# A change to a kernel

A Trainium2 kernel in Tile for eight cores. Each change is traced through the code before it is run; then its result is given, and at the end why.

## The inputs

From the reference program:

~~~python
kernel_name = 'mk_flamingo_gated_d2_seqx_r4_9e6c19'
~~~

The reference program's inputs, by name, type and shape, before any split over the cores:

~~~text
x: bfloat16 [4, 512, 256]
ctx_2048: bfloat16 [4, 512, 512]
g_xattn: bfloat16 [2]
g_ffn: bfloat16 [2]
L0_xattn_w_qkv: bfloat16 [768, 256]
L0_xattn_w_proj: bfloat16 [256, 256]
L0_xattn_b_proj: bfloat16 [256]
L0_ffn_Win: bfloat16 [256, 64]
L0_ffn_bin_: bfloat16 [64]
L0_ffn_W1: bfloat16 [64, 16]
L0_ffn_b1: bfloat16 [64, 16]
L0_ffn_W2: bfloat16 [64, 16]
L0_ffn_b2: bfloat16 [64]
L0_ffn_Wout: bfloat16 [64, 256]
L0_ffn_bout: bfloat16 [256]
L1_xattn_Wq: bfloat16 [256, 1024]
L1_xattn_Wkv: bfloat16 [512, 2048]
L1_xattn_null_kv: bfloat16 [2, 64]
L1_xattn_Wout: bfloat16 [1024, 256]
L1_xattn_ln_scale: bfloat16 [256]
L1_xattn_ln_bias: bfloat16 [256]
L1_ffn_Wg: bfloat16 [256, 8]
L1_ffn_bg: bfloat16 [8]
L1_ffn_W1: bfloat16 [8, 256, 1024]
L1_ffn_W2: bfloat16 [8, 1024, 256]
L1_ffn_W3: bfloat16 [8, 256, 1024]
~~~

## The kernel

This version passes the check below. Parts that the changes do not touch are left out, as marked.

~~~python
from contextlib import ExitStack
import concourse.bass as bass
import concourse.tile as tile
from concourse import mybir, masks
from concourse.dve_ops import TENSOR_MUL_SAT
BF = mybir.dt.bfloat16
F32 = mybir.dt.float32
FH = mybir.dt.float16
I32 = mybir.dt.int32
U32 = mybir.dt.uint32
ACT = mybir.ActivationFunctionType
ALU = mybir.AluOpType
AX = mybir.AxisListType
ET = mybir.EngineType
# ... lines 15 to 21 left out
def input_shard_spec():
    return {"x": (PAIR, None, None), "ctx_2048": (PAIR, None, None)}
def forward(tc, ins, mine, outer, psS, psO, psM, safe):
    nc = tc.nc
    DT = BF if safe else FH
    es = ExitStack()
    cst = es.enter_context(tc.sbuf_pool(name="cst", bufs=1))
    wk = es.enter_context(tc.sbuf_pool(name="wk", bufs=1))
    sm = es.enter_context(tc.sbuf_pool(name="sm", bufs=4))
    att_cm = tc.sbuf_pool(name="att", bufs=1)
    at = att_cm.__enter__()
    early_cm = tc.sbuf_pool(name="early", bufs=1, side="right")
# ... lines 34 to 46 stand in the diff
    half = pid % 2
    xv = ins["x"][0].rearrange("(n t p) d -> n p t d", n=2, p=128)
    xin = cst.tile([128, 4, 256], BF, name="xin")
    ctx = ea.tile([128, 4, 512], BF, name="ctx")
# ... lines 51 to 60 stand in the diff
    zc1 = cst.tile([128, 1], F32, name="zc1")
    dv.memset(zc1[:], 0.0)
    junk = cst.tile([128, 1], F32, name="junk")
    ac.activation(junk[:], zc1[:], ACT.Exp)
    wkv = ea.tile([128, 4, 2048], BF, name="wkv")
    for c0 in (0, 1024, 512, 1536):
        nc.sync.dma_start(out=wkv[:, :, c0:c0 + 512], in_=ins["L1_xattn_Wkv"].rearrange("(c p) f -> p c f", p=128)[:, :, c0:c0 + 512])
    def load(pool, name, shape, src, p0=None):
# ... lines 69 to 82 stand in the diff
    nc.sync.dma_start(out=nkc[0:64, :], in_=ins["L1_xattn_null_kv"][0].unsqueeze(1))
    nc.sync.dma_start(out=nkc[64:128, :], in_=ins["L1_xattn_null_kv"][0].unsqueeze(1))
    nvb = load(cst, "nvb", [16, 64], ins["L1_xattn_null_kv"][1].partition_broadcast(16))
    lns = load(ea, "lns", [128, 256], ins["L1_xattn_ln_scale"].partition_broadcast(128))
    lnb = load(ea, "lnb", [128, 256], ins["L1_xattn_ln_bias"].partition_broadcast(128))
    wg = load(cst, "wg", [128, 2, 8], ins["L1_ffn_Wg"].rearrange("(k p) e -> p k e", p=128))
    bgb = load(cst, "bgb", [128, 8], ins["L1_ffn_bg"].partition_broadcast(128))
    wo1 = load(cst, "wo1", [128, 8, 256], ins["L1_xattn_Wout"].rearrange("(k p) d -> p k d", p=128))
    W1, W3, W2 = [], [], []
    for e in range(8):
        W1.append(load(cst, f"mw1_{e}", [128, 2, 1024], ins["L1_ffn_W1"][e].rearrange("(k p) h -> p k h", p=128)))
        if e < 4:
            W3.append(load(cst, f"mw3_{e}", [128, 2, 1024], ins["L1_ffn_W3"][e].rearrange("(k p) h -> p k h", p=128)))
    vaug = at.tile([128, 8, 16, 32], BF, name="vaug")
    ident = cst.tile([128, 128], BF, name="ident")
# ... lines 98 to 117 stand in the diff
    iof = cst.tile([128, 256], BF, name="iof")
    io8 = cst.tile([128, 8], F32, name="io8")
    ios = cst.tile([128, 2], F32, name="ios")
    onesh = cst.tile([128, 128], FH, name="onesh")
    ltrih = cst.tile([128, 128], FH, name="ltrih")
    rk0 = cst.tile([128, 256], BF, name="rk0")
    rk1 = cst.tile([128, 128], BF, name="rk1")
    def late_consts():
        gp.iota(iof[:], [[1, 256]], base=0, channel_multiplier=0, allow_small_or_imprecise_dtypes=True)
        gp.iota(io8[:], [[1, 8]], base=0, channel_multiplier=0, allow_small_or_imprecise_dtypes=True)
        gp.iota(ios[:], [[256, 2]], base=1, channel_multiplier=2, allow_small_or_imprecise_dtypes=True)
        gp.iota(sel4[:], [[-32, 4]], base=0, channel_multiplier=1, allow_small_or_imprecise_dtypes=True)
        gp.tensor_scalar(sel4[:], sel4[:], 0.0, None, ALU.is_equal)
        gp.tensor_copy(onesh[:], ones[:])
        yield
        gp.affine_select(ltrih[:], onesh[:], [[1, 128]], ALU.is_gt, 0.0, base=0, channel_multiplier=-1)
        gp.tensor_tensor(rk1[:], ltrih[:], ltrih[:], ALU.add)
        gp.tensor_tensor(rk1[:], rk1[:], ident[:], ALU.add)
        yield
        gp.tensor_copy(rk0[:, 0:128], rk1[:])
        gp.tensor_scalar(rk0[:, 128:256], ones[:], 2.0, None, ALU.mult)
        yield
    def stats(src, eps):
        st = sm.tile([128, 6], F32, name="st")
        mv = sm.tile([128, 2], F32, name="mv")
        ve = sm.tile([128, 1], F32, name="ve")
        rs = sm.tile([128, 1], F32, name="rs")
        dv.bn_stats(st[:], src)
        dv.bn_aggr(mv[:], st[:])
# ... lines 147 to 268 stand in the diff
    k1T = at.tile([128, 8, 512], DT, name="k1T")
    v1 = at.tile([128, 4, 16, 65], DT, name="v1")
    nkb = cst.tile([128, 8, 16], BF, name="nkb")
# ... lines 272 to 288 stand in the diff
        gp.memset(nkb[:], 0.0)
        for t in range(8):
            gp.tensor_copy(nkb[0:64, t, 2 * t:2 * t + 1], nkc[0:64, :])
            gp.tensor_copy(nkb[64:128, t, 2 * t + 1:2 * t + 2], nkc[64:128, :])
        nvt = ea.tile([16, 16, 65], BF, name="nvt")
        gp.memset(nvt[:], 1.0)
        yield
        for h in range(16):
            gp.tensor_copy(nvt[:, h, 0:64], nvb[:])
        gp.affine_select(nvx[:], nvt[:], [[1, 16], [0, 65]], ALU.is_equal, 0.0, base=0, channel_multiplier=-1)
        yield
    if safe:
        idf = cst.tile([128, 128], F32, name="idf")
        dv.tensor_copy(idf[:], ident[:])
# ... lines 303 to 306 left out
        selh = cst.tile([128, 16], F32, name="selh")
        dv.tensor_tensor(selh[:], selc[:, 0, 0:16], selc[:, 1, 0:16], ALU.add)
        dv.tensor_tensor(selh[:], selh[:], selc[:, 2, 0:16], ALU.add)
        dv.tensor_tensor(selh[:], selh[:], selc[:, 3, 0:16], ALU.add)
        def neg_max_rows(mx, name):
            mp = cst.tile([128, 4, 32], F32, name="mp")
# ... lines 313 to 319 stand in the diff
            return mT
        def max0(qt):
            mx = cst.tile([128, 16], F32, name="mx0")
            for h in range(16):
                ft, g, eo = h // 8, (h % 8) // 2, h % 2
                S = psS.tile([128, 2, 512], F32, name="Sm", tag="s")
                q = qz[32 * g:32 * g + 32, ft, qt, eo, :]
                mm(S[:, 0, :], q, ctxT[32 * g:32 * g + 32, ft, :], start=True, stop=True)
                mm(S[:, 1, :], q, kT[32 * g:32 * g + 32, ft, :], start=True, stop=True)
# ... lines 329 to 335 stand in the diff
            dv.tensor_copy(nl[:], pn[:, 0:16])
            mx = cst.tile([128, 16], F32, name="mx1")
            for t in range(8):
                for o in range(2):
                    S = psS.tile([128, 2, 512], F32, name="Sm", tag="s")
                    mm(S[:, 0, :], q1[64 * o:64 * o + 64, t, :], k1T[64 * o:64 * o + 64, t, :], start=True, stop=True)
                    dv.tensor_reduce(mx[:, 2 * t + o:2 * t + o + 1], S[:, 0, :], AX.X, ALU.max)
# ... lines 343 to 349 left out
    def keys0(kt, ft):
        return ctxT[:, ft, 128 * kt:128 * kt + 128] if kt < 4 else kT[:, ft, 128 * (kt - 4):128 * (kt - 4) + 128]
    class Tile0:
        def __init__(s, qt, kp, f):
            s.qt, s.kp, s.f = qt, kp, f
        def scores(s):
            ft, g2 = s.f // 2, s.f % 2
            s.S = psS.tile([128, 2, 2, 256], F32, name="S", tag="s")
            for kk in range(2):
                for gi in range(2):
                    g = 2 * g2 + gi
                    mm(s.S[:, gi, kk, :], keys0(2 * s.kp + kk, ft)[32 * g:32 * g + 32, :],
                       qz[32 * g:32 * g + 32, ft, s.qt, :, :], start=True, stop=not safe, skip_group_check=safe)
                    if safe:
                        for eo in range(2):
                            h = 8 * ft + 2 * g + eo
                            mm(s.S[:, gi, kk, 128 * eo:128 * eo + 128], selh[32 * g:32 * g + 32, h:h + 1].to_broadcast([32, 128]),
                               M0[s.qt][32 * g:32 * g + 32, :], start=False, stop=(eo == 1), skip_group_check=True)
        def exp(s):
            s.P = at.tile([128, 2, 2, 2, 128], BF, name="P", tag="P", bufs=3)
            ac.activation(s.P[:].rearrange("p a b c d -> p (a b c d)"), s.S[:].rearrange("p a b c -> p (a b c)"), ACT.Exp, scale=0.25)
        def av(s):
            qt, kp, f = s.qt, s.kp, s.f
            if kp == 0 and f == 0:
                O0[qt] = psO.tile([128, 4, 128], F32, name="O0", tag="o")
                mm(O0[qt][:].rearrange("p a b -> p (a b)"), zrow[:, 0:128], zrow[:, 0:512], start=True, stop=False, skip_group_check=True)
            O = O0[qt]
            for kk in range(2):
                for j in range(4):
                    mm(O[32 * j:32 * j + 32, f, :], vaug[:, 2 * kp + kk, 4 * f + j, :], s.P[:, j // 2, kk, j % 2, :],
                       start=False, stop=(kp == 3 and f == 3 and kk == 1), skip_group_check=True)
            if kp == 3:
                if f == 0:
                    OnL0[qt] = wk.tile([128, 4, 128], FH, name="On", bufs=2)
                zs = wk.tile([128, 128], F32, name="zs", bufs=2)
                dv.stream_shuffle(zs[:], O[:, f, :], SHUF)
                dv.reciprocal(zr0[qt][:, f, :], zs[:])
                dv.tensor_tensor(OnL0[qt][:, f, :], O[:, f, :], zr0[qt][:, f, :], ALU.mult)
    O0 = {}
    O1 = {}
    class Tile1:
        def __init__(s, qt, t):
            s.qt, s.t = qt, t
        def scores(s):
            q1 = q1s[s.qt]
            s.S = psS.tile([128, 2, 4, 128], F32, name="S1", tag="s")
            for kt in range(4):
                for o in range(2):
                    mm(s.S[:, o, kt, :], k1T[64 * o:64 * o + 64, s.t, 128 * kt:128 * kt + 128], q1[64 * o:64 * o + 64, s.t, :],
                       start=True, stop=not safe, skip_group_check=safe)
                    if safe:
                        h = 2 * s.t + o
                        mm(s.S[:, o, kt, :], selh[64 * o:64 * o + 32, h:h + 1].to_broadcast([32, 128]), M1[s.qt][64 * o:64 * o + 32, :],
                           start=False, stop=True, skip_group_check=True)
# ... lines 404 to 410 stand in the diff
                    mm(pn[0:16, 0:128], idf[0:16, 0:16], M1[s.qt][0:16, :], start=False, stop=True, skip_group_check=True)
                pnT[s.qt] = wk.tile([16, 128], BF, name="pnT")
                ac.activation(pnT[s.qt][:], pn[0:16, 0:128], ACT.Exp, scale=0.125)
            s.P = at.tile([128, 2, 4, 128], BF, name="P1", tag="P", bufs=3)
            ac.activation(s.P[:].rearrange("p a b c -> p (a b c)"), s.S[:].rearrange("p a b c -> p (a b c)"), ACT.Exp, scale=0.125)
        def av(s):
            qt = s.qt
            if s.t == 0:
                OnL1[qt] = wk.tile([128, 16, 64], DT, name="On1")
            for o in range(2):
# ... lines 421 to 423 left out
                if h == a:
                    Ot = psO.tile([128, 512], F32, name="O1", tag="o")
                    O1[gi] = Ot
                    mm(Ot[:, 0:65 * (b - a)], pnT[qt][:], nvx[:, a:b, :], start=True, stop=False, skip_group_check=True)
                Ov = O1[gi][:, 0:65 * (b - a)].rearrange("p (h c) -> p h c", c=65)
                for kt in range(4):
                    mm(Ov[:, h - a, :], s.P[:, o, kt, :], v1[:, kt, h, :], start=False, stop=(h == b - 1 and kt == 3), skip_group_check=True)
                if h == b - 1:
# ... lines 432 to 435 left out
                    dv.tensor_tensor(OnL1[qt][:, a:b, :], Ov[:, :, 0:64], zr[:, 0:b - a].unsqueeze(2).to_broadcast([128, b - a, 64]), ALU.mult)
# ... lines 437 to 441 left out
    def out_transposes(qt, gi):
        if gi == 0:
            OTs[qt] = wk.tile([128, 8, 128], DT, name="OT")
        a, b = BATCH[gi]
        Onf = OnL1[qt][:].rearrange("p h d -> p (h d)")
        transpose_to(lambda p: dv.tensor_copy(OTs[qt][:, a:b, :], p), [Onf[:, 128 * k:128 * k + 128] for k in range(a, b)])
# ... lines 448 to 506 stand in the diff
        mm(pp[:, 0:256], OTs[qt][:, 7, :], wo1[:, 7, :], start=False, stop=True)
        mv, rs = stats(pp[:, 0:256], 1e-6)
        a1 = wk.tile([128, 256], F32, name="a1")
        dv.scalar_tensor_tensor(a1[:], pp[:, 0:256], mv[:, 0:1], gsc[:], ALU.subtract, ALU.mult)
        x3 = wk.tile([128, 256], F32, name="x3")
# ... lines 512 to 525 stand in the diff
        dv.tensor_tensor(lg[:], pl[:, 0:8], bgb[:], ALU.add)
        mx = sm.tile([128, 8], F32, name="mx")
        ix = sm.tile([128, 8], U32, name="ix")
        dv.max_with_indices(mx[:], ix[:], lg[:])
        ixf = sm.tile([128, 2], F32, name="ixf")
        dv.tensor_copy(ixf[:], ix[:, 0:2])
        oh1 = sm.tile([128, 8], F32, name="oh1")
        dv.tensor_scalar(oh1[:], io8[:], ixf[:, 0:1], None, ALU.is_equal)
        oh2 = sm.tile([128, 8], F32, name="oh2")
        dv.tensor_scalar(oh2[:], io8[:], ixf[:, 1:2], None, ALU.is_equal)
        M = sm.tile([128, 8], BF, name="M")
        dv.tensor_tensor(M[:], oh1[:], oh2[:], ALU.add)
# ... lines 538 to 540 left out
        ac.activation(th[:], dm[:], ACT.Tanh, scale=0.5)
        yield
        w1 = sm.tile([128, 1], F32, name="w1")
        dv.tensor_scalar(w1[:], th[:], 0.5, 0.5, ALU.mult, ALU.add)
        w2 = sm.tile([128, 1], F32, name="w2")
        dv.tensor_scalar(w2[:], th[:], -0.5, 0.5, ALU.mult, ALU.add)
        w8 = sm.tile([128, 8], F32, name="w8")
        dv.tensor_scalar(w8[:], oh1[:], w1[:], None, ALU.mult)
        dv.scalar_tensor_tensor(w8[:], oh2[:], w2[:], w8[:], ALU.mult, ALU.add)
        dv.scalar_tensor_tensor(x3b[:], X[:], tg[:, 3:4], x3[:], ALU.mult, ALU.add)
        T[qt] = (X, x3b, M, w8)
        yield
    def moe():
        mo = es.enter_context(tc.sbuf_pool(name="mo", bufs=1, reuse_waits="tile"))
        X, x3b, M, w8 = ([T[q][i] for q in range(2)] for i in range(4))
# ... lines 556 to 565 stand in the diff
        cn = sm.tile([1, 16], I32, name="cn")
        cf = sm.tile([1, 8], F32, name="cf")
        dv.tensor_scalar(cn[:, 0:8], pc[0:1, 0:8], 1.0, 256.0, ALU.max, ALU.min)
        dv.tensor_scalar(cf[:], pc[0:1, 0:8], 128.5, 255.0, ALU.is_gt, ALU.mult)
        dv.tensor_scalar(cn[:, 8:16], cf[:], 1.0, None, ALU.add)
        WHY = "clamped to 1..256 on the vector engine"
        def load_counts(ey, o):
            _, v = nc.values_load_multi_w_load_instructions(cn[0:1, o:o + 8], engines=(ey,), min_val=1, max_val=256,
                                                            skip_runtime_bounds_check_because=WHY)
            return v
        def set_shapes(eng, o, dims):
            for i in range(0, 8, 4):
                eng.move_shape([eng.shape_register(o + i + k) for k in range(4)], dims[i:i + 4])
        pos = sm.tile([128, 2, 8], F32, name="pos")
        sw = mo.tile([128, 2, 8, 256], BF, name="sw")
# ... lines 581 to 606 stand in the diff
            for a in range(2):
                dv.tensor_scalar(sTs[e][:, a, :], pp[:, 0:256], ios[:, a:a + 1], None, ALU.is_equal)
        def hidden(e, jg):
            rp, ra, rd1 = pe.shape_register(e), ac.shape_register(e), dv.shape_register(8 + e)
            H = psS.tile([128, 2, 2, 256], F32, name="H", tag="s")
            for a, W in enumerate((W1, W3)):
                for j in range(2):
                    c0 = 128 * (2 * jg + j)
                    for k in range(2):
                        mm(H[:, a, j, :].shape_from_register(rp), W[e][:, k, c0:c0 + 128], xsr[e % 3][:, k, :].shape_from_register(rp),
                           start=(j == 0 and k == 0), stop=(j == 1 and k == 1), skip_group_check=True)
            s1 = mo.tile([128, 2, 256], BF, name="s1", bufs=3)
            g = gts[(4 * e + jg) % 3]
            ac.activation(s1[:].shape_from_register(ra), H[:, 0].shape_from_register(ra), ACT.Silu)
            for j in range(2):
                dv.custom_op(TENSOR_MUL_SAT, out=g[:, j, :].shape_from_register(rd1), in0=s1[:, j, :].shape_from_register(rd1), in1=H[:, 1, j, :].shape_from_register(rd1), s0=BFMAX, s1=-BFMAX)
        def down(e, jg):
            if jg == 0:
                pys[e] = psO.tile([128, 2, 256], F32, name="py", tag="o")
            py, g = pys[e], gts[(4 * e + jg) % 3]
            r2 = pe.shape_register(8 + e)
            for j in range(2):
                w = W2[e][:, 2 * jg + j, :]
                mm(py[:, 0, :], g[:, j, 0:128], w, start=(jg == 0 and j == 0), stop=False, skip_group_check=True)
                mm(py[:, 1, :].shape_from_register(r2), g[:, j, 128:256], w.shape_from_register(r2),
                   start=False, stop=(jg == 3 and j == 1), skip_group_check=True)
            if jg == 3:
                ys[e] = mo.tile([128, 2, 256], BF, name="y", bufs=2)
                ac.copy(ys[e][:, 0, :], py[:, 0, :])
                ra2 = ac.shape_register(8 + e)
                ac.activation(ys[e][:, 1, :].shape_from_register(ra2), py[:, 1, :].shape_from_register(ra2), ACT.Copy)
        def scatter(e):
            r2 = pe.shape_register(8 + e)
            for a in range(2):
                for t in range(2):
                    o, r = po[:, t, :], ys[e][:, a, :]
# ... lines 643 to 652 stand in the diff
                if jg == 0 and e > 0:
                    down(e - 1, 3)
                elif jg > 0:
                    down(e, jg - 1)
                if jg == 1 and e < 7:
                    gather(e + 1)
                if jg == 2:
# ... lines 660 to 664 left out
        for t in range(2):
            dv.scalar_tensor_tensor(mine[:, t, :], po[:, t, :], tg[:, 3:4], x3b[t][:], ALU.mult, ALU.add)
# ... lines 667 to 670 left out
    def drain(g):
        for _ in g:
            pass
    def advance(g, k=1):
        for _ in range(k):
            next(g, None)
    gx, gw, gk, gn, gl = prep_x(), prep_w(), kv1(), nullprep(), late_consts()
    gm = [mid(0), mid(1)]
    gt = [tail(0), tail(1)]
    tiles = [Tile0(q, kp, f) for q in range(2) for kp in range(4) for f in range(4)] + [Tile1(q, t) for q in range(2) for t in range(8)]
    n = len(tiles)
    def open_late():
        early_cm.__exit__(None, None, None)
        la = es.enter_context(tc.sbuf_pool(name="late", bufs=1, side="right", reuse_waits="tile"))
        for e in range(8):
            if e >= 4:
                W3.append(load(la, f"mw3_{e}", [128, 2, 1024], ins["L1_ffn_W3"][e].rearrange("(k p) h -> p k h", p=128)))
            W2.append(load(la, f"mw2_{e}", [128, 8, 256], ins["L1_ffn_W2"][e].rearrange("(k p) d -> p k d", p=128)))
    if safe:
# ... lines 690 to 734 stand in the diff
    drain(gt[0])
# ... lines 736 to 742 stand in the diff
                mm(pz[:, c:c + 4], zr0[q][:, f, :], sel4[:], start=True, stop=True, skip_group_check=True)
        zk = cst.tile([128, 64], F32, name="zk")
        gp_ok = cst.tile([128, 64], F32, name="zok")
        dv.tensor_copy(zall[:, 32:64], pz[:, 0:32])
        gp.tensor_scalar(zk[:, 0:32], zall[:, 0:32], Z_LO, None, ALU.is_ge)
        gp.tensor_scalar(gp_ok[:, 0:32], zall[:, 0:32], Z_HI, None, ALU.is_le)
        gp.tensor_scalar(zk[:, 32:64], zall[:, 32:64], 1.0 / Z_HI, None, ALU.is_ge)
        gp.tensor_scalar(gp_ok[:, 32:64], zall[:, 32:64], 1.0 / Z_LO, None, ALU.is_le)
# ... lines 751 to 757 stand in the diff
    att_cm.__exit__(None, None, None)
    moe()
    es.close()
    return flag
def kernel(tc, ins, outs):
    nc = tc.nc
# ... lines 764 to 770 stand in the diff
            fv = nc.values_load(flag[0:1, 0:1], min_val=0, max_val=1)
            with tc.If(fv == 1):
                forward(tc, ins, mine, outer, psS, psO, psM, True)
        with tc.sbuf_pool(name="fin", bufs=1) as fin:
            every = fin.tile([128, 8, 2, 256], BF, name="every")
            ov = out.rearrange("b (h t p) d -> p (b h) t d", h=2, p=128)
# ... lines 777 to 782 left out
~~~

## The check

Each version is built for the chip and then run in the instruction-level simulator with its race detector on. The run must end, and the outputs must be finite and agree with the reference within bounds. A version can fail by a data race, a semaphore race, a deadlock, NaN or inf, wrong values, a read of memory that it has not written, or a refusal by the build. The simulator fills memory that was never written with NaN and refuses most reads of bytes that still belong to an earlier tile. Tile gives a tile its slot at its first write; tiles of one tag take their slots in the order in which the code first writes them, while other ready work may be reordered; a deadlock over slots is found when the kernel is built. The race detector takes semaphore waits and drains, with what follows from them, as order. Queue order serves between TensorE's matmuls and transposes, except in the row-tile case below; on another engine it does not order a compute instruction's write after an earlier compute instruction's read, whatever the distance. It also counts as data races, when nothing orders them, two engines on one PSUM bank and 32-partition quadrant, reads included; two matmuls from different row tiles of one tiling mode into one bank and quadrant; and two Pool instructions in which different Q7 cores both read or both write the same 16 partitions, the cores being counted from each operand's start partition. A wait on an engine's compute instruction covers its earlier compute instructions. Most reads of SBUF or PSUM bytes last written under another tensor's name are refused, padding included.

## Change 1, to the kernel above

~~~diff
--- before.py
+++ after.py
@@ -34,13 +34,20 @@
     ea = early_cm.__enter__()
     mm = nc.tensor.matmul
     pe, ac, dv, gp = nc.tensor, nc.scalar, nc.vector, nc.gpsimd
-    es.enter_context(tc.manual_schedule(engines={ET.PE, ET.Activation}))
+    es.enter_context(tc.manual_schedule(engines={ET.PE, ET.Activation, ET.DVE, ET.Pool}))
     zw = cst.tile([128, 512], BF, name="zw")
     dv.memset(zw[:], 0.0)
+    split = [False]
+    flip = [0]
+    def mtag(bulk=False):
+        if split[0]:
+            return "m1" if bulk else "m0"
+        flip[0] ^= 1
+        return f"m{flip[0]}"
     def warm(k):
         if safe:
             return
-        pt = psM.tile([128, 512], F32, name="pwarm", tag="m")
+        pt = psM.tile([128, 512], F32, name="pwarm", tag=mtag())
         for _ in range(k):
             mm(pt[:], zw[:, 0:128], zw[:], start=True, stop=True, skip_group_check=True)
     pid = nc.sync.partition_id()
@@ -51,10 +58,14 @@
     wqkv = ea.tile([128, 6, 256], BF, name="wqkv")
     wpr = ea.tile([128, 2, 256], BF, name="wpr")
     gg = cst.tile([128, 4], BF, name="gg")
+    wsrc = ins["L0_xattn_w_qkv"].rearrange("(t p) d -> p t d", p=128)
+    csrc = ins["ctx_2048"][0].rearrange("(t p) d -> p t d", p=128)
     nc.sync.dma_start(out=xin[:, 0:2, :], in_=xv[bass.ds(half, 1)].rearrange("o p t d -> p (o t) d"))
     nc.sync.dma_start(out=xin[:, 2:4, :], in_=xv[bass.ds(1 - half, 1)].rearrange("o p t d -> p (o t) d"))
-    ac.dma_start(out=wqkv[:], in_=ins["L0_xattn_w_qkv"].rearrange("(t p) d -> p t d", p=128))
-    ac.dma_start(out=ctx[:], in_=ins["ctx_2048"][0].rearrange("(t p) d -> p t d", p=128))
+    ac.dma_start(out=wqkv[:, 0:2, :], in_=wsrc[:, 0:2, :])
+    ac.dma_start(out=ctx[:, :, 0:256], in_=csrc[:, :, 0:256])
+    ac.dma_start(out=wqkv[:, 2:6, :], in_=wsrc[:, 2:6, :])
+    ac.dma_start(out=ctx[:, :, 256:512], in_=csrc[:, :, 256:512])
     ac.dma_start(out=gg[:, 0:2], in_=ins["g_xattn"].partition_broadcast(128))
     ac.dma_start(out=gg[:, 2:4], in_=ins["g_ffn"].partition_broadcast(128))
     ac.dma_start(out=wpr[:], in_=ins["L0_xattn_w_proj"].rearrange("(t p) d -> p t d", p=128))
@@ -69,14 +80,14 @@
         t = pool.tile(shape, BF, name=name)
         nc.sync.dma_start(out=t[:], in_=src)
         return t
-    win = load(ea, "win", [128, 2, 64], ins["L0_ffn_Win"].rearrange("(k p) m -> p k m", p=128))
-    w1b = load(ea, "w1b", [64, 1024], ins["L0_ffn_W1"].rearrange("m h -> (m h)").partition_broadcast(64))
-    w2b = load(ea, "w2b", [64, 1024], ins["L0_ffn_W2"].rearrange("m h -> (m h)").partition_broadcast(64))
-    b1r = load(ea, "b1r", [1, 1024], ins["L0_ffn_b1"].rearrange("m h -> (m h)").unsqueeze(0))
-    binc = load(ea, "binc", [64, 1], ins["L0_ffn_bin_"].unsqueeze(1))
-    b2c = load(ea, "b2c", [64, 1], ins["L0_ffn_b2"].unsqueeze(1))
-    wo0 = load(ea, "wo0", [64, 256], ins["L0_ffn_Wout"][:, :])
-    bo0 = load(ea, "bo0", [1, 256], ins["L0_ffn_bout"].unsqueeze(0))
+    win = load(cst, "win", [128, 2, 64], ins["L0_ffn_Win"].rearrange("(k p) m -> p k m", p=128))
+    w1b = load(cst, "w1b", [64, 1024], ins["L0_ffn_W1"].rearrange("m h -> (m h)").partition_broadcast(64))
+    b1c = load(cst, "b1c", [128, 8], ins["L0_ffn_b1"].rearrange("m h -> (m h)").rearrange("(j p) -> p j", p=128))
+    w2c = load(cst, "w2c", [128, 8], ins["L0_ffn_W2"].rearrange("m h -> (m h)").rearrange("(j p) -> p j", p=128))
+    binc = load(cst, "binc", [64, 1], ins["L0_ffn_bin_"].unsqueeze(1))
+    b2c = load(cst, "b2c", [64, 1], ins["L0_ffn_b2"].unsqueeze(1))
+    wo0 = load(cst, "wo0", [64, 256], ins["L0_ffn_Wout"][:, :])
+    bo0 = load(cst, "bo0", [128, 256], ins["L0_ffn_bout"].partition_broadcast(128))
     bpr = load(cst, "bpr", [128, 256], ins["L0_xattn_b_proj"].partition_broadcast(128))
     wq1 = load(cst, "wq1", [128, 2, 1024], ins["L1_xattn_Wq"].rearrange("(k p) f -> p k f", p=128))
     nkc = cst.tile([128, 1], BF, name="nkc")
@@ -98,20 +109,13 @@
     masks.make_identity(nc, ident[:])
     identh = cst.tile([128, 128], FH, name="identh")
     dv.tensor_copy(identh[:], ident[:])
-    ipart = cst.tile([128, 1], I32, name="ipart")
-    gp.iota(ipart[:], [[0, 1]], base=0, channel_multiplier=1)
-    gp.memset(vaug[:, :, :, 16:32], 1.0)
     nhalf = cst.tile([128, 4], F32, name="nhalf")
     dv.memset(nhalf[:], -0.5)
-    emi = cst.tile([128, 1], I32, name="emi")
-    dv.tensor_scalar(emi[:], ipart[:], 16, None, ALU.bitwise_and)
-    emk = cst.tile([128, 2], F32, name="emk")
-    dv.tensor_scalar(emk[:, 0:1], emi[:], 0, None, ALU.is_equal)
-    dv.tensor_scalar(emk[:, 1:2], emi[:], 16, None, ALU.is_equal)
     ones = cst.tile([128, 128], BF, name="ones")
     dv.memset(ones[:], 1.0)
     zrow = cst.tile([1, 512], BF, name="zrow")
     dv.memset(zrow[:], 0.0)
+    gp.memset(vaug[:, 0:4, :, 16:32], 1.0)
     tg = cst.tile([128, 4], F32, name="tg")
     zall = cst.tile([128, 64], F32, name="zall")
     sel4 = cst.tile([128, 4], F32, name="sel4")
@@ -147,122 +151,108 @@
         dv.tensor_scalar(ve[:], mv[:, 1:2], eps, None, ALU.add)
         gp.tensor_tensor(rs[:], ve[:], nhalf[:, 0:1], ALU.pow)
         return mv, rs
-    def layernorm(src, out, eps=1e-5):
-        mv, rs = stats(src, eps)
+    def normalize(src, out, mvrs):
+        mv, rs = mvrs
         dv.tensor_scalar(out, src, mv[:, 0:1], rs[:], ALU.subtract, ALU.mult)
     def transpose_to(dst_fn, srcs):
         dt = srcs[0].dtype
-        pt = psM.tile([128, 8, 128], dt, name="pt", tag="m")
+        pt = psM.tile([128, 8, 128], dt, name="pt", tag=mtag())
         for i, s in enumerate(srcs):
             pe.transpose(pt[:, i, :], s, (identh if dt == FH else ident)[:])
         dst_fn(pt[:, 0:len(srcs), :])
-    wqT = ea.tile([128, 2, 768], BF, name="wqT")
+    wqT = ea.tile([128, 2, 512], BF, name="wqT")
     xn0 = ea.tile([128, 4, 256], FH, name="xn0")
     xnT = ea.tile([128, 2, 512], FH, name="xnT")
     ctxT = at.tile([128, 4, 512], BF, name="ctxT")
     qz = at.tile([128, 2, 2, 2, 128], DT, name="qz")
     kT = at.tile([128, 2, 512], DT, name="kT")
-    def trans_w(k):
-        transpose_to(lambda p: ac.copy(wqT[:, k, :], p.rearrange("p a b -> p (a b)")),
-                     [wqkv[:, t, 128 * k:128 * k + 128] for t in range(6)])
+    wqm = ea.tile([128, 2, 2, 256], BF, name="wqm")
+    dv.memset(wqm[:], 0.0)
+    def trans_wq():
+        pt = psM.tile([128, 8, 128], BF, name="ptq", tag=mtag())
+        for k in range(2):
+            for t in range(2):
+                pe.transpose(pt[:, 2 * k + t, :], wqkv[:, t, 128 * k:128 * k + 128], ident[:])
+        pv = pt[:, 0:4, :].rearrange("p (k t) (g o d) -> p k t g o d", k=2, o=2, d=16)
+        wv = wqm[:].rearrange("p k e (t g o d) -> p k e t g o d", t=2, o=2, d=16)
+        for k in range(2):
+            for eo in range(2):
+                ac.copy(wv[:, k, eo, :, :, eo, :], pv[:, k, :, :, eo, :])
+    def trans_wkv():
+        transpose_to(lambda p: ac.copy(wqT[:], p.rearrange("p (k t) c -> p k (t c)", k=2)),
+                     [wqkv[:, 2 + t, 128 * k:128 * k + 128] for k in range(2) for t in range(4)])
     def trans_ctx(c, eng):
         transpose_to(lambda p: eng(ctxT[:, c:c + 2, :], p.rearrange("p (c t) k -> p c (t k)", c=2)),
                      [ctx[:, t, 128 * (c + i):128 * (c + i) + 128] for i in range(2) for t in range(4)])
     def trans_x(tp):
         transpose_to(lambda p: dv.tensor_copy(xnT[:, :, 256 * tp:256 * tp + 256], p.rearrange("p (k t) q -> p k (t q)", k=2)),
                      [xn0[:, 2 * tp + t, 128 * k:128 * k + 128] for k in range(2) for t in range(2)])
-    def q_proj(ft):
-        pq = psM.tile([128, 512], F32, name="pq", tag="m")
-        for k in range(2):
-            mm(pq[:, 0:256], wqT[:, k, 128 * ft:128 * ft + 128], xnT[:, k, 0:256], start=(k == 0), stop=(k == 1))
-        for eo in range(2):
-            dv.tensor_scalar(qz[:, ft, :, eo, :], pq[:, 0:256].rearrange("p (t q) -> p t q", t=2), emk[:, eo:eo + 1], None, ALU.mult)
+    def q_proj(qt):
+        for ft in range(2):
+            pq = psM.tile([128, 2, 128], F32, name="pq", tag=mtag())
+            for eo in range(2):
+                for k in range(2):
+                    mm(pq[:, eo, :], wqm[:, k, eo, 128 * ft:128 * ft + 128], xnT[:, k, 128 * qt:128 * qt + 128], start=(k == 0), stop=(k == 1))
+            dv.tensor_copy(qz[:, ft, qt, :, :], pq[:])
     warm(9)
-    trans_w(0)
-    trans_w(1)
-    warm(3)
+    trans_wq()
+    warm(2)
+    sts = [stats(xin[:, t, :], 1e-5) for t in range(2)]
     for t in range(2):
-        layernorm(xin[:, t, :], xn0[:, t, :])
+        normalize(xin[:, t, :], xn0[:, t, :], sts[t])
+    gp.tensor_copy(vaug[:, 0:4, :, 0:16], ctx[:, :, 256:512].rearrange("p t (h d) -> p t h d", d=16))
     trans_ctx(0, ac.copy)
     trans_x(0)
-    warm(2)
     q_proj(0)
-    q_proj(1)
-    warm(2)
+    trans_wkv()
     ac.activation(tg[:], gg[:], ACT.Tanh)
-    gp.tensor_copy(vaug[:, 0:4, :, 0:16], ctx[:, :, 256:512].rearrange("p t (h d) -> p t h d", d=16))
     wpP = cst.tile([128, 4, 256], BF, name="wpP")
     xb0 = cst.tile([128, 2, 256], BF, name="xb0")
     gsc = cst.tile([128, 256], F32, name="gsc")
     gbi = cst.tile([128, 256], F32, name="gbi")
     def prep_x():
+        q_proj(1)
+        sts = [stats(xin[:, t, :], 1e-5) for t in range(2, 4)]
+        gp.memset(vaug[:, 4:8, :, 16:32], 1.0)
+        yield
         for t in range(2, 4):
-            layernorm(xin[:, t, :], xn0[:, t, :])
-            yield
+            normalize(xin[:, t, :], xn0[:, t, :], sts[t - 2])
+        yield
         trans_x(1)
         yield
         for ft in range(2):
-            pk = psM.tile([128, 512], F32, name="pk", tag="m")
+            pk = psM.tile([128, 512], F32, name="pk", tag=mtag())
             for k in range(2):
-                mm(pk[:], wqT[:, k, 256 + 128 * ft:256 + 128 * ft + 128], xnT[:, k, :], start=(k == 0), stop=(k == 1))
+                mm(pk[:], wqT[:, k, 128 * ft:128 * ft + 128], xnT[:, k, :], start=(k == 0), stop=(k == 1))
             dv.tensor_copy(kT[:, ft, :], pk[:])
             yield
         for tp in range(2):
-            pv = psM.tile([128, 2, 256], F32, name="pv", tag="m")
+            pv = psM.tile([128, 2, 256], F32, name="pv", tag=mtag())
             for t in range(2):
                 for k in range(2):
-                    mm(pv[:, t, :], xnT[:, k, 256 * tp + 128 * t:256 * tp + 128 * t + 128], wqT[:, k, 512:768], start=(k == 0), stop=(k == 1))
+                    mm(pv[:, t, :], xnT[:, k, 256 * tp + 128 * t:256 * tp + 128 * t + 128], wqT[:, k, 256:512], start=(k == 0), stop=(k == 1))
             dv.tensor_copy(vaug[:, 4 + 2 * tp:6 + 2 * tp, :, 0:16], pv[:].rearrange("p t (h d) -> p t h d", d=16))
             yield
-    w1k = ea.tile([64, 1024], BF, name="w1k")
-    w2k = ea.tile([64, 1024], BF, name="w2k")
-    winT = ea.tile([64, 2, 128], BF, name="winT")
-    winE = cst.tile([128, 2, 1024], DT, name="winE")
-    w2o = cst.tile([128, 8, 256], DT, name="w2o")
-    bz = cst.tile([128, 8], F32, name="bz")
+    w1k = cst.tile([64, 1024], BF, name="w1k")
+    w2s = cst.tile([128, 8, 64], BF, name="w2s")
     bo = cst.tile([128, 256], F32, name="bo")
     def prep_w():
-        trans_ctx(2, dv.tensor_copy)
-        yield
         wprP = ea.tile([128, 2, 16, 32], BF, name="wprP")
         gp.memset(wprP[:], 0.0)
         gp.tensor_copy(wprP[:, :, :, 0:16], wpr[:].rearrange("p t (h d) -> p t h d", d=16))
+        yield
+        yield
+        transpose_to(lambda p: dv.tensor_copy(wpP[:], p.rearrange("p (f t) c -> p f (t c)", f=4)),
+                     [wprP[:, t, 4 * f:4 * f + 4, :].rearrange("p j d -> p (j d)") for f in range(4) for t in range(2)])
         gp.affine_select(w1k[:], w1b[:], [[1, 64], [0, 16]], ALU.is_equal, 0.0, base=0, channel_multiplier=-1)
-        gp.affine_select(w2k[:], w2b[:], [[1, 64], [0, 16]], ALU.is_equal, 0.0, base=0, channel_multiplier=-1)
         yield
         for t in range(2):
             dv.scalar_tensor_tensor(xb0[:, t, :], bpr[:], tg[:, 0:1], xin[:, t, :], ALU.mult, ALU.add)
-        yield
-        transpose_to(lambda p: dv.tensor_copy(wpP[:], p.rearrange("p (f t) c -> p f (t c)", f=4)),
-                     [wprP[:, t, 4 * f:4 * f + 4, :].rearrange("p j d -> p (j d)") for f in range(4) for t in range(2)])
-        yield
-        ptw = psM.tile([128, 8, 128], BF, name="ptw", tag="m")
-        for k in range(2):
-            pe.transpose(ptw[0:64, k, :], win[:, k, :], ident[:])
-        dv.tensor_copy(winT[:], ptw[0:64, 0:2, :])
-        yield
-        for k in range(2):
-            for j in range(2):
-                pw = psM.tile([128, 512], F32, name="pw", tag="m")
-                mm(pw[:], winT[:, k, :], w1k[:, 512 * j:512 * j + 512], start=True, stop=True)
-                dv.tensor_copy(winE[:, k, 512 * j:512 * j + 512], pw[:])
-                yield
-        for j in range(4):
-            pw = psM.tile([128, 512], F32, name="pw", tag="m")
-            for i in range(2):
-                mm(pw[:, 256 * i:256 * i + 256], w2k[:, 128 * (2 * j + i):128 * (2 * j + i) + 128], wo0[:], start=True, stop=True)
-            dv.tensor_copy(w2o[:, 2 * j:2 * j + 2, :], pw[:].rearrange("p (a b) -> p a b", a=2))
-            yield
-        pb = psM.tile([128, 512], F32, name="pb", tag="m")
-        for j in range(8):
-            mm(pb[:, j:j + 1], w1k[:, 128 * j:128 * j + 128], binc[:], start=True, stop=False, skip_group_check=True)
-            mm(pb[:, j:j + 1], b1r[:, 128 * j:128 * j + 128], ones[0:1, 0:1], start=False, stop=True, skip_group_check=True)
-        dv.tensor_copy(bz[:], pb[:, 0:8])
-        yield
-        pb2 = psM.tile([128, 512], F32, name="pb2", tag="m")
-        mm(pb2[:, 0:256], b2c[:].to_broadcast([64, 128]), wo0[:], start=True, stop=False)
-        mm(pb2[:, 0:256], ones[0:1, :], bo0[:], start=False, stop=True)
-        dv.tensor_scalar(bo[:], pb2[:, 0:256], tg[:, 2:3], None, ALU.mult)
+        w2t = ea.tile([128, 8, 64], BF, name="w2t")
+        gp.affine_select(w2t[:], w2c[:].unsqueeze(2).to_broadcast([128, 8, 64]), [[128, 8], [-16, 64]], ALU.is_ge, 0.0, base=0, channel_multiplier=1)
+        gp.affine_select(w2s[:], w2t[:], [[-128, 8], [16, 64]], ALU.is_ge, 0.0, base=15, channel_multiplier=-1)
+        yield
+        dv.tensor_scalar(bo[:], bo0[:], tg[:, 2:3], None, ALU.mult)
         gp.tensor_scalar(gsc[:], lns[:], tg[:, 1:2], None, ALU.mult)
         gp.tensor_scalar(gbi[:], lnb[:], tg[:, 1:2], None, ALU.mult)
         yield
@@ -272,17 +262,23 @@
     nvx = cst.tile([16, 16, 65], BF, name="nvx")
     def kv1():
         gp.memset(v1[:, :, :, 64:65], 1.0)
+        trans_ctx(2, dv.tensor_copy)
+        yield
         for b in range(2):
             for t in range(4 * b, 4 * b + 4):
-                pk = psM.tile([128, 512], F32, name="pk", tag="m")
+                pk = psM.tile([128, 512], F32, name="pk", tag=mtag(True))
                 for c in range(4):
                     mm(pk[:], wkv[:, c, 128 * t:128 * t + 128], ctxT[:, c, :], start=(c == 0), stop=(c == 3))
+                    if c == 1:
+                        yield
                 dv.tensor_copy(k1T[:, t, :], pk[:])
                 yield
             for kt in range(4):
-                pk = psM.tile([128, 512], F32, name="pk", tag="m")
+                pk = psM.tile([128, 512], F32, name="pk", tag=mtag(True))
                 for c in range(4):
                     mm(pk[:], ctxT[:, c, 128 * kt:128 * kt + 128], wkv[:, c, 1024 + 512 * b:1024 + 512 * b + 512], start=(c == 0), stop=(c == 3))
+                    if c == 1:
+                        yield
                 dv.tensor_copy(v1[:, kt, 8 * b:8 * b + 8, 0:64], pk[:].rearrange("p (h d) -> p h d", d=64))
                 yield
     def nullprep():
@@ -313,7 +309,7 @@
             dv.memset(mp[:], 0.0)
             for g in range(4):
                 dv.tensor_scalar(mp[:, g, 0:16], mx, -1.0, None, ALU.mult)
-            pm = psM.tile([128, 512], F32, name="pm", tag="m")
+            pm = psM.tile([128, 512], F32, name="pm", tag=mtag())
             mm(pm[:, 0:128], mp[:].rearrange("p a b -> p (a b)"), idf[:], start=True, stop=True)
             mT = cst.tile([128, 128], F32, name=name)
             dv.tensor_copy(mT[:], pm[:, 0:128])
@@ -329,7 +325,7 @@
                 dv.tensor_reduce(mx[:, h:h + 1], S[:].rearrange("p a b -> p (a b)"), AX.X, ALU.max)
             return neg_max_rows(mx[:], f"m0_{qt}")
         def max1(qt, q1):
-            pn = psM.tile([128, 512], F32, name="pnm", tag="m")
+            pn = psM.tile([128, 512], F32, name="pnm", tag=mtag())
             for t in range(8):
                 mm(pn[:, 0:16], q1[:, t, :], nkb[:, t, :], start=(t == 0), stop=(t == 7))
             nl = cst.tile([128, 16], F32, name="nl")
@@ -404,7 +400,7 @@
         def exp(s):
             if s.t == 0:
                 q1 = q1s[s.qt]
-                pn = psM.tile([128, 512], F32, name="pn", tag="m")
+                pn = psM.tile([128, 512], F32, name="pn", tag=mtag())
                 for t in range(8):
                     mm(pn[0:16, 0:128], nkb[:, t, :], q1[:, t, :], start=(t == 0), stop=(t == 7 and not safe), skip_group_check=safe)
                 if safe:
@@ -448,59 +444,71 @@
     x2bs = {}
     def mid(qt):
         On = OnL0[qt]
-        pp = psM.tile([128, 512], F32, name="pp", tag="m")
+        pp = psM.tile([128, 512], F32, name="pp", tag=mtag())
         for f in range(4):
             mm(pp[:, 0:256], On[:, f, :], wpP[:, f, :], start=(f == 0), stop=(f == 3))
         x1 = wk.tile([128, 256], F32, name="x1")
         dv.scalar_tensor_tensor(x1[:], pp[:, 0:256], tg[:, 0:1], xb0[:, qt, :], ALU.mult, ALU.add)
-        xn = wk.tile([128, 256], FH, name="xn")
-        layernorm(x1[:], xn[:])
+        sts = stats(x1[:], 1e-5)
         x1b = wk.tile([128, 256], F32, name="x1b")
         gp.tensor_tensor(x1b[:], x1[:], bo[:], ALU.add)
         yield
-        yield
+        xn = wk.tile([128, 256], FH, name="xn")
+        normalize(x1[:], xn[:], sts)
         yield
         xT = wk.tile([128, 2, 128], FH, name="xT")
         transpose_to(lambda p: dv.tensor_copy(xT[:], p), [xn[:, 0:128], xn[:, 128:256]])
         yield
+        ps = psM.tile([128, 512], F32, name="ps", tag=mtag())
+        for k in range(2):
+            mm(ps[0:64, 0:128], win[:, k, :], xT[:, k, :], start=(k == 0), stop=(k == 1))
+        sT = wk.tile([64, 128], DT, name="sTf")
+        dv.tensor_scalar(sT[:], ps[0:64, 0:128], binc[:], None, ALU.add)
+        yield
         hT = wk.tile([128, 8, 128], DT, name="hT")
         for jg in range(2):
-            ph = psM.tile([128, 4, 128], F32, name="ph", tag="m")
+            ph = psM.tile([128, 4, 128], F32, name="ph", tag=mtag())
             for j in range(4):
-                for k in range(2):
-                    mm(ph[:, j, :], winE[:, k, 128 * (4 * jg + j):128 * (4 * jg + j) + 128], xT[:, k, :], start=(k == 0), stop=(k == 1))
+                mm(ph[:, j, :], w1k[:, 128 * (4 * jg + j):128 * (4 * jg + j) + 128], sT[:], start=True, stop=True)
             for j in range(4):
-                dv.tensor_scalar(hT[:, 4 * jg + j, :], ph[:, j, :], bz[:, 4 * jg + j:4 * jg + j + 1], 0.0, ALU.add, ALU.max)
+                dv.tensor_scalar(hT[:, 4 * jg + j, :], ph[:, j, :], b1c[:, 4 * jg + j:4 * jg + j + 1], 0.0, ALU.add, ALU.max)
             yield
-        po = psM.tile([128, 512], F32, name="po", tag="m")
+        pg = psM.tile([128, 512], F32, name="pgf", tag=mtag())
         for j in range(8):
-            mm(po[:, 0:256], hT[:, j, :], w2o[:, j, :], start=(j == 0), stop=(j == 7))
+            mm(pg[0:64, 0:128], w2s[:, j, :], hT[:, j, :], start=(j == 0), stop=(j == 7))
+        gT = wk.tile([64, 128], DT, name="gT")
+        dv.tensor_scalar(gT[:], pg[0:64, 0:128], b2c[:], None, ALU.add)
+        yield
+        po = psM.tile([128, 512], F32, name="po", tag=mtag())
+        mm(po[:, 0:256], gT[:], wo0[:], start=True, stop=True)
         x2 = wk.tile([128, 256], F32, name="x2")
         dv.scalar_tensor_tensor(x2[:], po[:, 0:256], tg[:, 2:3], x1b[:], ALU.mult, ALU.add)
-        xn2 = wk.tile([128, 256], FH, name="xn2")
-        layernorm(x2[:], xn2[:])
+        sts = stats(x2[:], 1e-5)
         x2bs[qt] = wk.tile([128, 256], F32, name="x2b", bufs=2)
         gp.tensor_tensor(x2bs[qt][:], x2[:], gbi[:], ALU.add)
         yield
-        yield
+        xn2 = wk.tile([128, 256], FH, name="xn2")
+        normalize(x2[:], xn2[:], sts)
         yield
         xT2 = wk.tile([128, 2, 128], FH, name="xT2")
         transpose_to(lambda p: dv.tensor_copy(xT2[:], p), [xn2[:, 0:128], xn2[:, 128:256]])
         yield
         q1 = wk.tile([128, 8, 128], DT, name="q1", bufs=2)
         for t4 in range(2):
-            pq = psM.tile([128, 4, 128], F32, name="pq1", tag="m")
+            pq = psM.tile([128, 4, 128], F32, name="pq1", tag=mtag())
             for t in range(4):
                 for k in range(2):
                     mm(pq[:, t, :], wq1[:, k, 128 * (4 * t4 + t):128 * (4 * t4 + t) + 128], xT2[:, k, :], start=(k == 0), stop=(k == 1))
             dv.tensor_copy(q1[:, 4 * t4:4 * t4 + 4, :], pq[:])
-            yield
+            if t4 == 0:
+                yield
         q1s[qt] = q1
         if safe:
             M1[qt] = max1(qt, q1)
+        yield
     T = {}
     def tail(qt):
-        pp = psM.tile([128, 512], F32, name="pp1", tag="m")
+        pp = psM.tile([128, 512], F32, name="pp1", tag=mtag())
         for k in range(7):
             mm(pp[:, 0:256], OTs[qt][:, k, :], wo1[:, k, :], start=(k == 0), stop=False)
         out_transposes(qt, 2)
@@ -512,14 +520,13 @@
         dv.scalar_tensor_tensor(x3[:], a1[:], rs[:], x2bs[qt][:], ALU.mult, ALU.add)
         yield
         X = wk.tile([128, 256], FH, name="X", bufs=2)
-        layernorm(x3[:], X[:])
-        yield
+        normalize(x3[:], X[:], stats(x3[:], 1e-5))
         yield
         XT = wk.tile([128, 2, 128], FH, name="XT")
         transpose_to(lambda p: dv.tensor_copy(XT[:], p), [X[:, 0:128], X[:, 128:256]])
         x3b = wk.tile([128, 256], F32, name="x3b", bufs=2)
         yield
-        pl = psM.tile([128, 512], F32, name="pl", tag="m")
+        pl = psM.tile([128, 512], F32, name="pl", tag=mtag())
         for k in range(2):
             mm(pl[:, 0:8], XT[:, k, :], wg[:, k, :], start=(k == 0), stop=(k == 1))
         lg = sm.tile([128, 8], F32, name="lg")
@@ -556,10 +563,11 @@
         gts = [mo.tile([128, 2, 256], BF, name=f"g{i}") for i in range(3)]
         for t in gts:
             gp.memset(t[:], 0.0)
-        pc = psM.tile([128, 512], F32, name="pc", tag="m")
+        split[0] = True
+        pc = psM.tile([128, 512], F32, name="pc", tag=mtag(True))
         for t in range(2):
             mm(pc[0:1, 0:8], ones[:, 0:1], M[t][:], start=(t == 0), stop=(t == 1))
-        pr = psM.tile([128, 512], F32, name="pr", tag="m")
+        pr = psM.tile([128, 512], F32, name="pr", tag=mtag())
         mm(pr[:, 0:8], ltrih[:], M[0][:], start=True, stop=True, skip_group_check=True)
         mm(pr[:, 8:16], ltrih[:], M[1][:], start=True, stop=False, skip_group_check=True)
         mm(pr[:, 8:16], ones[:], M[0][:], start=False, stop=True, skip_group_check=True)
@@ -581,26 +589,27 @@
         for t in range(2):
             dv.scalar_tensor_tensor(pos[:, t, :], pr[:, 8 * t:8 * t + 8], 1.0, M[t][:], ALU.add, ALU.mult)
             dv.tensor_scalar(pos[:, t, :], pos[:, t, :], -1.0, None, ALU.add)
-        for e in range(8):
+        def gather_matrix(e):
             for t in range(2):
-                (dv if e < 2 else gp).tensor_scalar(sw[:, t, e, :], iof[:], pos[:, t, e:e + 1], w8[t][:, e:e + 1], ALU.is_equal, ALU.mult)
+                dv.tensor_scalar(sw[:, t, e, :], iof[:], pos[:, t, e:e + 1], w8[t][:, e:e + 1], ALU.is_equal, ALU.mult)
+        gather_matrix(0)
         set_shapes(pe, 0, [[(1, v)] for v in load_counts(ET.PE, 0)])
         set_shapes(ac, 0, [[(1, v), (256, 2)] for v in load_counts(ET.Activation, 0)])
         set_shapes(dv, 8, [[(1, v)] for v in load_counts(ET.DVE, 0)])
-        po = psM.tile([128, 2, 256], F32, name="pout", tag="m")
+        po = psM.tile([128, 2, 256], F32, name="pout", tag=mtag(True))
         mm(po[:].rearrange("p a b -> p (a b)"), zrow[:, 0:128], zrow[:, 0:512], start=True, stop=False, skip_group_check=True)
         xsr = [mo.tile([128, 2, 256], BF, name=f"xs{i}") for i in range(3)]
         pys, ys, sTs, Hs = {}, {}, {}, {}
         def gather(e):
             rp, ra = pe.shape_register(e), ac.shape_register(e)
-            pg = psM.tile([128, 2, 256], F32, name="pg", tag="m")
+            pg = psM.tile([128, 2, 256], F32, name="pg", tag=mtag())
             for k in range(2):
                 for t in range(2):
                     mm(pg[:, k, :].shape_from_register(rp), X[t][:, 128 * k:128 * k + 128], sw[:, t, e, :].shape_from_register(rp),
                        start=(k == 0 and t == 0), stop=(k == 1 and t == 1), skip_group_check=True)
             ac.activation(xsr[e % 3][:].shape_from_register(ra), pg[:].shape_from_register(ra), ACT.Copy)
         def scatter_matrix(e):
-            pp = psM.tile([128, 512], F32, name="pcode", tag="m")
+            pp = psM.tile([128, 512], F32, name="pcode", tag=mtag())
             mm(pp[:, 0:256], M[0][:, e:e + 1].to_broadcast([128, 128]), rk0[:], start=True, stop=False, skip_group_check=True)
             mm(pp[:, 128:256], M[1][:, e:e + 1].to_broadcast([128, 128]), rk1[:], start=False, stop=True, skip_group_check=True)
             sTs[e] = mo.tile([128, 2, 256], BF, name="sT", bufs=3)
@@ -643,10 +652,13 @@
                     if a == 1:
                         o, r = (v.shape_from_register(r2) for v in (o, r))
                     mm(o, sTs[e][:, a, 128 * t:128 * t + 128], r, start=False, stop=(e == 7 and a == 1 and t == 1), skip_group_check=True)
+        gather_matrix(1)
         gather(0)
         for e in range(8):
             for jg in range(4):
                 hidden(e, jg)
+                if jg == 1 and e < 6:
+                    gather_matrix(e + 2)
                 if e == 0 and jg == 0:
                     set_shapes(pe, 8, [[(1, v)] for v in load_counts(ET.PE, 8)])
                     set_shapes(ac, 8, [[(1, v)] for v in load_counts(ET.Activation, 8)])
@@ -690,45 +702,47 @@
         drain(gx)
         M0[0] = max0(0)
         M0[1] = max0(1)
+    split[0] = True
+    chain = [gx, gw, gm[0], gm[1], gt[0]]
+    starts = {0: gx, 7: gw, 17: gm[0], 32: gm[1], 41: gt[0]}
+    cur = [gx]
     tiles[0].scores()
     tiles[1].scores()
     for i in range(n):
         step[0] = i
+        cur[0] = starts.get(i, cur[0])
+        if i == 32:
+            split[0] = False
         tiles[i].exp()
         need = {8: gx, 32: gm[0], 40: gm[1]}.get(i + 2)
+        fast = i >= 32
         if need is not None:
             tiles[i].av()
             drain(need)
-            if i + 2 == 40:
-                pass
             tiles[i + 2].scores()
+            if fast:
+                advance(cur[0])
         else:
             if i + 2 < n:
                 tiles[i + 2].scores()
+            if fast:
+                advance(cur[0])
             tiles[i].av()
         for d in [d for d in due if d[0] <= i]:
             due.remove(d)
             d[1]()
-        if i < 6:
-            advance(gx, 2)
-        if 1 <= i < 16:
-            advance(gw)
+        advance(cur[0])
+        if i > 4:
             advance(gl)
-        if i >= 6:
             advance(gn)
-        if 5 <= i < 30 and (i % 3 or i > 16):
-            advance(gk)
-        if i == 29:
+        if 1 <= i < 32:
+            advance(gk, 2 if i % 8 == 7 else 1)
+        if i == 30:
             drain(gw)
             drain(gn)
+        if i == 31:
             drain(gk)
             open_late()
-        if 16 <= i < 30:
-            advance(gm[0], 1)
-        if 32 <= i < 38 :
-            advance(gm[1], 2)
-        if i >= 40 and i < 47:
-            advance(gt[0], 1)
     for d in due:
         d[1]()
     ac.activation(junk[:], zc1[:], ACT.Silu)
@@ -736,7 +750,7 @@
     drain(gt[1])
     flag = None
     if not safe:
-        pz = psM.tile([128, 512], F32, name="pz", tag="m")
+        pz = psM.tile([128, 512], F32, name="pz", tag=mtag())
         for q in range(2):
             for f in range(4):
                 c = 16 * q + 4 * f
@@ -751,7 +765,7 @@
         gp.tensor_tensor(zk[:], zk[:], gp_ok[:], ALU.mult)
         zm = cst.tile([128, 1], BF, name="zm")
         dv.tensor_reduce(zm[:], zk[:], AX.X, ALU.min)
-        pf = psM.tile([128, 512], F32, name="pf", tag="m")
+        pf = psM.tile([128, 512], F32, name="pf", tag=mtag())
         mm(pf[0:1, 0:1], zm[:], ones[:, 0:1], start=True, stop=True)
         flag = outer.tile([1, 1], I32, name="flag")
         dv.tensor_scalar(flag[:], pf[0:1, 0:1], 1e9 if FORCE else 127.5, None, ALU.is_lt)
@@ -764,7 +778,7 @@
     ins = {k: v[tuple([slice(None)] * len(v.shape))] for k, v in ins.items()}
     out = outs[0][:, :, :]
     with (tc.sbuf_pool(name="outer", bufs=1) as outer, tc.psum_pool(name="psS", bufs=2) as psS,
-          tc.psum_pool(name="psO", bufs=2) as psO, tc.psum_pool(name="psM", bufs=2) as psM):
+          tc.psum_pool(name="psO", bufs=2) as psO, tc.psum_pool(name="psM", bufs=1) as psM):
         mine = outer.tile([128, 2, 256], BF, name="mine")
         flag = forward(tc, ins, mine, outer, psS, psO, psM, False)
         if SAFE:
~~~

### Trace

1. Hunks in order.
 - Manual order now also covers DVE and Pool. `mtag` gives psM tags m0/m1 (alternating, or m0 with m1 for bulk once `split[0]` is set).
 - The wqkv and ctx DMAs are cut in pieces.
 - win, w1b, wo0 and the biases move from `ea` to `cst`. New: b1c, w2c [128,8] and bo0 [128,256].
 - ipart, emi and emk go. The vaug ones are memset in two halves.
 - `layernorm` becomes `stats` plus `normalize`. The q mask moves into `wqm`, and wqT shrinks to 512 columns.
 - `prep_w` drops winE, w2o and bz, and gains w2s. kv1 takes `trans_ctx(2)` and yields in mid-group.
 - `mid` runs four small products. `tail` loses a yield.
 - moe builds `sw` lazily on DVE, and the driver loop is re-timed. psM has bufs=1.

2. PSUM banks. psS holds 2 × 4 KiB = 4 banks, psO 2, and psM m0 plus m1 2. That makes 8 of 8, and no printed allocation keeps the old tag "m".

3. Do two live psM tiles meet on one tag?
 - While split, i<32: kv1's pk sits in m1 across its `if c == 1: yield`. Nothing else asks for `mtag(True)` before `drain(gk)` at i=31, and `split[0] = False` comes at i=32. The m0 users finish their reads within one step.
 - In `tail`, pp stays open across `out_transposes(qt, 2)`. split is False there, so the two consecutive `mtag()` calls give different tags.
 - In moe, pc is m1 and pr is m0. pout (m1) follows the cn and cf reads of pc; pg (m0) follows the pos reads of pr. Each release precedes the next first write in code order.

4. Do the q weights still give the masked q? pt blocks 2k+t hold the transposed q blocks, and `wv[:, k, eo, :, :, eo, :]` is [128,2,4,16], like `pv[:, k, :, :, eo, :]`. Column bit 16 selects eo, as emk did on partitions. The rest of wqm is zero from `dv.memset(wqm[:], 0.0)`, traced earlier. wqT block 4k+t puts k in columns 0:256 and v in 256:512, which match the new slices.

5. The FFN algebra. w1k[p, 16m+h] is W1[m,h] only for m = p, so ph is s·W1. b1c[p,j] = b1[128j+p] matches row 128j+p.
 - w2t keeps 128j+p−16m ≥ 0, and w2s also 16m+15−128j−p ≥ 0. Hence m = floor((128j+p)/16), the right group of 16.
 - pg[0:64] sums j=0..7, b2c is added, and wo0 has K=64. bo = bo0·tg[2] enters through x1b. The values agree with the removed folded form apart from rounding.

6. New operands. binc, b1c and b2c are bf16 pointer scalars. The Trainium skill's VectorE page says a [P,1] scalar may have any 1/2/4-byte dtype, and only two pointer scalars need to match; the second scalar here is an immediate or absent. Every new SBUF/PSUM operand starts at partition 0. Pool's affine_select touches SBUF only. The strided b1c load costs one descriptor per element, which the skill's DMA page treats as slow, not illegal.

7. Does anything live in `ea` after `open_late()` at i=31? gm[1] runs at i=32..38 and reads win, w1k, w2s, wo0, binc, b1c and b2c, all in `cst`. wkv, wqm, xnT, lns, w2t and nvt have their readers in gx, gw, gk and gn, which are drained by then. For space, `cst` loses winE and w2o (8192 B) and gains about 6.4 KiB, while wk gains 512 B. The total falls.

8. Are reads traced after writes?
 - gx: six advances at i=0..5, then a drain at i=6 before tiles[8].scores, the first to read kT. q_proj(1) is its first step, well before tile 16.
 - gw: started at i=7 with six yields, so finished by i=13.
 - gm[0] starts at 17 and reads wpP, bo and OnL0[0] (complete at av 15).
 - kv1 has 1+32 steps and gets 31 plus 4 extra advances by i=31. v1 is first read at i=32.
 - gm[1]: i=32..37 gives 12 advances, and q1s[1] is set before tiles[40].scores.
 - gt[0] at 41 follows av 39, later than the old start at i=40. On1 and OT for qt=1 appear to be first written only later; the exact BATCH trips are in left-out lines.

9. The safe pass: max1(0) runs in gm[0]'s 12th step, at i=28. gk has had 27+3=30 advances, and k1T is complete after 1+16+8=25.
 - Can its `Sm` tiles deadlock? S29 and S30 hold both slots, so the first Sm waits for exp 29 and the second for exp 30. Both are later in the code but on ACT; their scores are already issued, P26 and P27 are consumed, and no printed ACT instruction between needs max1. ACT runs ahead.
 - max1(1) falls at i=37, waiting on exp 38 and exp 39. P35 and P36 are consumed by then. DVE manual order adds no cycle, because neither exp needs DVE.

10. Split statistics. mv and rs now live across a yield. sm has bufs=4, at most two sets are held, and no other stats call falls between in gx, gm or gt. The wk tiles with bufs=1 are reused only after gm[0] is drained at i=30.

11. moe. sw[0] and sw[1] are written before the loop, and e+2 at jg 1 of trip e. gather(1) at e=0 reads sw[1]; gather(7) at e=6 reads sw[7], written at e=5. The last write is at e=5, as `e < 6` gives. DVE already ran this form for e<2.

12. Lines 303–306, which build selc, are left out. Whether they use the removed ipart is not shown, and no printed line does.

13. No fault found. The riskiest new access is max1's S slots at i=28 and i=37 under DVE manual order. It is closed by the ready exps on ACT, with P at bufs=3. The version is forecast to pass; what risk remains lies in unseen lines and builder checks on the bf16 scalars.

Verdict before the run: it passes the check (chance of passing: 78 in 100).

### Result

The version passed the check.

## Why change 1 passed

A near version deadlocked:

~~~text
concourse.bass_interp.DeadlockException: Deadlock detected!
Tile pg_2066 (needed by I-2067, InstMatmult from kernel.py::607) is waiting for a slot of tag 'm1' of pool 'psM' (bufs=1); all of that tag's slots are held by pout_1974.
If the tiles on a line above must be live at the same time, raise bufs= for their tag or give some of them another tag.
Core 0, ins I-2068, InstMatmult from kernel.py::607 deadlocked waiting for instruction I-2067, InstMatmult from kernel.py::607 to start in instruction I-2068
Core 0, ins I-2069, InstMatmult from kernel.py::607 deadlocked waiting for instruction I-2068, InstMatmult from kernel.py::607 to start in instruction I-2069
[cut]
~~~

From that version to this one:

~~~diff
--- before.py
+++ after.py
@@ -564,5 +564,6 @@
         for t in gts:
             gp.memset(t[:], 0.0)
-        pc = psM.tile([128, 512], F32, name="pc", tag=mtag())
+        split[0] = True
+        pc = psM.tile([128, 512], F32, name="pc", tag=mtag(True))
         for t in range(2):
             mm(pc[0:1, 0:8], ones[:, 0:1], M[t][:], start=(t == 0), stop=(t == 1))
@@ -596,5 +597,5 @@
         set_shapes(ac, 0, [[(1, v), (256, 2)] for v in load_counts(ET.Activation, 0)])
         set_shapes(dv, 8, [[(1, v)] for v in load_counts(ET.DVE, 0)])
-        po = psM.tile([128, 2, 256], F32, name="pout", tag=mtag())
+        po = psM.tile([128, 2, 256], F32, name="pout", tag=mtag(True))
         mm(po[:].rearrange("p a b -> p (a b)"), zrow[:, 0:128], zrow[:, 0:512], start=True, stop=False, skip_group_check=True)
         xsr = [mo.tile([128, 2, 256], BF, name=f"xs{i}") for i in range(3)]
@@ -704,5 +705,5 @@
     split[0] = True
     chain = [gx, gw, gm[0], gm[1], gt[0]]
-    starts = {0: gx, 7: gw, 17: gm[0], 32: gm[1], 40: gt[0]}
+    starts = {0: gx, 7: gw, 17: gm[0], 32: gm[1], 41: gt[0]}
     cur = [gx]
     tiles[0].scores()
~~~

The tightest place is `pout` in `moe()`. Its accumulation opens with `start=True, stop=False`, takes every `scatter`, and is read only at the end into `mine`. It therefore holds its psM slot while the `pg` and `pcode` tiles come and go, and each tag now has one slot.

`split[0] = True` in `moe()` with `mtag(True)` for `po` keeps `pout` alone in `m1`, while `mtag()` sends every `pg` and `pcode` to `m0`. `pc` is in `m1` before it, but its reads do not depend on `pout`.

In the near version `split[0]` was still False from i == 32, so `mtag()` alternated. `pout_1974` drew `m1`, and a later `pg_2066` from `gather` drew `m1` too. The message states it: the slot is held by `pout_1974`. That `pg` feeds an expert whose result must be scattered into `pout` before `pout` is read, so the slot can never be freed. The third line that differs, `41: gt[0]` in place of `40: gt[0]`, starts `tail(0)` one trip later; it allocates nothing in `moe()`, and the message does not turn on it.

The rule comes from the message and the code: with `bufs=1`, a tile live to the end must not share its tag with later tiles whose results it needs before its last read. The earlier kernel had one tag "m" with `bufs=2`, so `pout` held one slot and the rest used the other. Tile found the cycle at build, so nothing reached a chip.

The trace in hindsight. The forecast was right. Step 3 decided it: "pout (m1) follows the cn and cf reads of pc; pg (m0) follows the pos reads of pr" is the separation the near version lacked, though the step never names pout's long life as the danger.

Step 8 is false in "started at i=7 with six yields": `prep_w` has five, so it ends at i=12; the conclusion stands. The other counts hold when recounted: 1+32 steps for `kv1`, 31 plus 4 advances, 12 for `mid`.

Step 13 puts the greatest risk in the S slots of `max1`, not in psM. Steps 8 and 12 leave the BATCH trips and `selc` to left-out lines. The result closes the bf16 scalars of step 6 for build and simulator only.

To carry over. When one PSUM tag with two slots is split into two tags of one slot each, list the tiles that stay live to the end of a phase and check that no later tile, under the tag rule then in force, lands on their tag.
